# A change to a kernel

A Trainium2 kernel in raw Bass. Each change is traced through the code before it is run; then its result is given, and at the end why.

## The inputs

The reference program's inputs, by name, type and shape:

~~~text
L0_attn_x: float32 [8, 512, 128]
L0_attn_Wq: float32 [128, 128]
L0_attn_bq: float32 [128]
L0_attn_Wdown: float32 [128, 32]
L0_attn_bdown: float32 [32]
L0_attn_Wup: float32 [32, 256]
L0_attn_bup: float32 [256]
L0_attn_Wout: float32 [128, 128]
L0_attn_bout: float32 [128]
L0_ffn_ln1_weight: float32 [128]
L0_ffn_ln1_bias: float32 [128]
L0_ffn_ln2_weight: float32 [128]
L0_ffn_ln2_bias: float32 [128]
L0_ffn_qkv_weight: float32 [192, 128]
L0_ffn_proj_weight: float32 [128, 128]
L0_ffn_router_weight: float32 [128, 8]
L0_ffn_moe_w1: float32 [8, 128, 256]
L0_ffn_moe_w2: float32 [8, 256, 128]
~~~

## The kernel

This version passes the check below. Parts that the changes do not touch are left out, as marked.

~~~python
from contextlib import ExitStack
import numpy as np
import concourse.bass as bass
from concourse import mybir
F32 = mybir.dt.float32
BF16 = mybir.dt.bfloat16
U32 = mybir.dt.uint32
ALU = mybir.AluOpType
ACT = mybir.ActivationFunctionType
AX_X = mybir.AxisListType.X
P = 128
S, T, D = 8, 512, 128
TT = T // P
NT = S * TT
H, HD = 16, 8
LAT = 32
G, QH = 4, 4
GW = (QH + 2) * HD
QKV = G * GW
E, FF, TOPK = 8, 256, 2
FH = FF // P
CAP = int(np.ceil(S * T * TOPK / E * 1.25))
CT = CAP // P
SLOTS = E * CAP
EPS = 1e-5
# ... lines 26 to 32 stand in the diff
    expert_d = nc.dram_tensor("expert_rows", (SLOTS, D), F32, kind="Internal").ap()
    with ExitStack() as ctx:
        def sb(name, shape, dt=F32):
            return ctx.enter_context(nc.sbuf_tensor(name, shape, dt))
        def ps(name, shape, dt=F32):
            return ctx.enter_context(nc.psum_tensor(name, shape, dt))
        def sem(name):
            return ctx.enter_context(nc.semaphore(name))
        def room(of, at, *shape):
            n = int(np.prod(shape))
            names = [f"a{k}" for k in range(len(shape))]
            return of[:, at:at + n].rearrange(f"p ({' '.join(names)}) -> p {' '.join(names)}", **dict(zip(names, shape)))
        given = dict(identf=identf, ln1w=ln1w, ln1b=ln1b, wqkv=wqkv, wdown=wdown, bdown=bdown, wq=wq, bq=bq, ones1=ones1,
                     wupk=wupk, wupv=wupv, cos=cos, sin=sin, wproj=wproj, ln2w=ln2w, ln2b=ln2b, wrouter=wrouter,
                     wout=wout, bout=bout.partition_broadcast(P), rev8=rev8, ebase=ebase, dump=dump, tri=tri, allones=allones)
        sizes = dict(identf=[P, P], ln1w=[P, 1], ln1b=[P, 1], wqkv=[P, QKV], wdown=[P, LAT], bdown=[LAT, 1], wq=[P, D], bq=[1, D],
                     ones1=[1, P], wupk=[LAT + 1, D], wupv=[LAT + 1, D], cos=[P, TT * D], sin=[P, TT * D], wproj=[P, D],
                     ln2w=[P, 1], ln2b=[P, 1], wrouter=[P, E], wout=[P, D], bout=[P, D], rev8=[P, E], ebase=[P, E],
                     dump=[P, TOPK * NT], tri=[P, P], allones=[P, P])
        C = {n: sb("c_" + n, sizes[n], BF16 if n in ("tri", "allones") else F32) for n in given}
        xn_all = sb("xn_all", [P, S, TT, D])
        qkv_all = sb("qkv_all", [P, S, TT * QKV])
        qkv_t = qkv_all[:].rearrange("p s (a c) -> p s a c", a=TT)
        z2_all = qkv_all[:, :, 0:TT * D].rearrange("p s (a d) -> p s a d", a=TT)
        q_all = sb("q_all", [P, S, TT * D])
        k_all = sb("k_all", [P, S, TT * D])
# ... lines 59 to 64 stand in the diff
        ao = sb("ao", [P, 2, TT, D])
        stat = sb("stat", [P, NT, 6])
        mom = sb("mom", [P, 6, NT])
        eps = sb("eps", [P, 1])
        zeros = sb("zeros", [P, 1, D])
        flat = sb("flat", [P, 8 * CAP])
        zb = room(flat, 0, CHUNK, TT, D)
        xnb = room(flat, 0, 2, TT, D)
# ... lines 73 to 76 left out
        bT = room(flat, 6144, T)
        t1 = room(flat, 6656, 2, TT * D)
        t2 = room(flat, 7680, 2, TT * D)
        t3 = room(flat, 8704, 2, TT * D)
        turned_k = ((t1[:, 1], t2[:, 1]), (t3[:, 0], t3[:, 1]))
        xe = room(flat, 0, 2, CT, D)
        xeT = room(flat, 2 * CAP, CAP)
        hT = room(flat, 3 * CAP, FH, CAP)
# ... lines 85 to 94 stand in the diff
        sc = score[:, 0, 0:2 * S * S * QH].rearrange("p (l t s q) -> p l t s q", l=2, t=S, s=S)
        sc2 = score[:, 0, 2 * S * S * QH:].rearrange("p (l t s q) -> p l t s q", l=2, t=S, s=S)
        smax = hmax[:, 0, :].rearrange("p (l m) -> p l m", l=2)
# ... lines 98 to 106 stand in the diff
        gate_s = sb("gate_s", [P, 2, TOPK, TT])
        mask16 = sb("mask16", [P, NT, E], BF16)
        gather_at = sb("gather_at", [P, TOPK, NT], U32)
        scatter_at = sb("scatter_at", [P, TOPK, NT], U32)
        bank = [ps(f"bank{i}", [P, T]) for i in range(8)]
        names = """consts_in filled
            moments norm1 norm2 dev_done xnb_done zb_done xnT_ready xnT_done zT_ready lnT_done lat_ready lat_done
            bqkv_ready bqkv_done q_ready q_read k_ready k_done v_ready v_done q_done rope_q rope_k roped_k
# ... lines 115 to 127 stand in the diff
        def after(half, par):
            return (half, 1) if par == 0 else (half + 1, 0)
        def wait_past(eng, name, count):
            if not isinstance(count, int) or count > 0:
                eng.wait_ge(W[name] if isinstance(name, str) else name, count)
        def staggered(eng, first, second):
# ... lines 134 to 145 left out
        def in_pairs(eng, body):
            body(0, 0, False)
            body(0, 1, False)
            with eng.Fori(1, S // 2) as half:
                for par in range(2):
# ... lines 151 to 161 stand in the diff
                two_experts(2 * j + 1, 1)
                two_experts(2 * j + 2, 0)
# ... lines 164 to 169 stand in the diff
                i = eng.tensor_tensor(prodpv[:, lg, t, t:S], sc2[:, lg, t, t:S, :].unsqueeze(3).broadcast_to([P, S - t, QH, HD]),
                                      qkv_t[:, t, half, at:at + HD].unsqueeze(1).unsqueeze(1).broadcast_to([P, S - t, QH, HD]), ALU.mult)
            return i
        def qk_product(eng, dst, s, sp, a):
            at = slice(a * D, (a + 1) * D)
# ... lines 175 to 186 stand in the diff
                sp.dma_start(xn_all[:, s], x[s].rearrange("(a p) d -> p a d", p=P)).then_inc(x_in[s // CHUNK], 16)
            for n, src in given.items():
                sp.dma_start(C[n][:], src).then_inc(W["consts_in"], 16)
            sp.wait_ge(W["zero_done"], 1)
            for k in range(CT):
                sp.dma_start(slots_d[k * E * P:(k + 1) * E * P, :].rearrange("(p a) d -> p a d", p=P),
                             zeros[:].broadcast_to([P, E, D])).then_inc(W["zero_out"], 16)
            def load(half, par):
                e = ev(half, par)
                sp.dma_start(w1_sb[:, par], w1[e]).then_inc(w_in[par], 16)
                sp.dma_start(w2_sb[:, par], w2[e].rearrange("(f p) d -> p f d", p=P)).then_inc(w_in[par], 16)
# ... lines 198 to 204 stand in the diff
            sp.wait_ge(W["scattered"], 16 * NT * TOPK)
            load(0, 0)
            load(0, 1)
            with sp.Fori(0, E // 2 - 1) as half:
                for par in range(2):
                    store(half, par)
# ... lines 211 to 231 stand in the diff
            V.memset(zeros[:], 0.0).then_inc(W["zero_done"], 1)
            V.memset(eps[:], EPS)
            V.memset(latT[LAT:LAT + 1], 1.0)
            V.memset(sc, NEG).then_inc(W["filled"], 1)
# ... lines 236 to 247 left out
            def deviations(first, last, row, devs):
# ... lines 249 to 256 left out
                V.scalar_tensor_tensor(inv, dif, float(D // 4), sq, ALU.mult, ALU.add).then_inc(W["moments"], 1)
# ... lines 258 to 260 left out
            for c in range(2):
                first, last = c * CHUNK, (c + 1) * CHUNK
                dve.wait_ge(x_in[c], 16 * CHUNK)
# ... lines 264 to 281 left out
            def unit(half, par, steady):
                u = ev(half, par)
                some = steady or par
                for lg in range(2):
                    dve.wait_ge(W["qk_prod"], 2 * u + lg + 1)
# ... lines 287 to 290 left out
                V.tensor_reduce(smax, sc.rearrange("p l t s q -> p l (s q) t"), AX_X, ALU.max).then_inc(W["s_max"], 1)
# ... lines 292 to 294 left out
                V.tensor_tensor(sc2.rearrange("p l t s q -> p l t (s q)"), sc.rearrange("p l t s q -> p l t (s q)"),
                                smax.unsqueeze(2).broadcast_to([P, 2, S, S * QH]), ALU.subtract).then_inc(W["s_diff"], 1)
                dve.wait_ge(W["s_exp"], u + 1)
                V.tensor_reduce(ssum, sc2.rearrange("p l t s q -> p l (s q) t"), AX_X, ALU.add).then_inc(W["s_sum"], 1)
# ... lines 299 to 301 left out
                V.tensor_tensor(sc2.rearrange("p l t s q -> p l t (s q)"), sc2.rearrange("p l t s q -> p l t (s q)"),
                                ssum.unsqueeze(2).broadcast_to([P, 2, S, S * QH]), ALU.mult).then_inc(W["s_prob"], 1)
# ... lines 304 to 308 left out
            def rotated(half, par):
                s = ev(half, par)
                dve.wait_ge(W["rope_k"], s + 1)
                V.tensor_tensor(k_all[:, s, :], turned_k[par][0], turned_k[par][1], ALU.add).then_inc(W["roped_k"], 1)
            def residual(half, par, steady):
# ... lines 314 to 319 left out
                V.tensor_tensor(halves(t2[:, 0])[:, :, 1, :], halves(q)[:, :, 0, :], halves(C["sin"][:])[:, :, 1, :],
                                ALU.mult).then_inc(W["q_read"], 1)
                dve.wait_ge(W["proj_ready"], s + 1)
                V.tensor_tensor(xn_all[:, s], bank[2 + par][:].rearrange("p (a d) -> p a d", a=TT), xn_all[:, s], ALU.add).then_inc(W["h1_done"], 1)
                dve.wait_ge(W["q_read"], s + 1)
                V.tensor_tensor(q, t1[:, 0], t2[:, 0], ALU.add).then_inc(W["rope_q"], 1)
# ... lines 326 to 344 left out
            def keep_logits(half, par, steady):
                s = ev(half, par)
                dve.wait_ge(W["logit_ready"], s + 1)
                V.tensor_copy(logit[:].rearrange("p (s a) e -> p s (a e)", a=TT)[:, s, :], bank[6 + par][:, 0:TT * E]).then_inc(W["logit_kept"], 1)
            staggered(dve, third_norm, keep_logits)
            def step(ins):
                link("route", ins)
            lg = logit[:]
            full = lambda v: v[:].unsqueeze(2).broadcast_to([P, NT, E])
            each = lambda v: v[:].unsqueeze(1).broadcast_to([P, NT, E])
# ... lines 355 to 364 stand in the diff
            dve.wait_ge(W["route_exp"], 1)
            step(V.tensor_scalar(tmp1[:], gate[:, 1, :], 1.0, None, ALU.add))
            step(V.reciprocal(gate[:, 0, :], tmp1[:]))
            step(V.tensor_tensor(gate[:, 1, :], gate[:, 1, :], gate[:, 0, :], ALU.mult))
            V.tensor_tensor(mask16[:], onehot[:, 0], onehot[:, 1], ALU.add).then_inc(W["mask_done"], 1)
            dve.wait_ge(W["pos_ready"], 1)
            tot = bank[1][:, 0:NT * E].rearrange("p (n e) -> p n e", e=E)
            pos = bank[0][:, 0:NT * E].rearrange("p (n e) -> p n e", e=E)
            step(V.tensor_copy(cum[:, 0], tot))
            src, sh = 0, 1
            while sh < NT:
                step(V.tensor_copy(cum[:, 1 - src, 0:sh, :], cum[:, src, 0:sh, :]))
                step(V.tensor_tensor(cum[:, 1 - src, sh:, :], cum[:, src, sh:, :], cum[:, src, 0:NT - sh, :], ALU.add))
                src, sh = 1 - src, 2 * sh
            step(V.tensor_tensor(cum[:, src], cum[:, src], tot, ALU.subtract))
            step(V.tensor_tensor(cum[:, src], cum[:, src], pos, ALU.add))
            place, fits = cum[:, src], cum[:, 1 - src]
# ... lines 382 to 392 stand in the diff
                step(V.tensor_tensor(fit1[:], fit1[:], dmp, ALU.mult))
# ... lines 394 to 465 stand in the diff
                    s = ev(half, par)
                    V.tensor_copy(gate_s[:, par], gate[:].rearrange("p k (s a) -> p k s a", a=TT)[:, :, s, :]).then_inc(W["gate_in"], 1)
# ... lines 468 to 484 stand in the diff
            pe.wait_ge(W["consts_in"], n_consts)
            pe.wait_ge(W["filled"], 1)
            def transposes(dst, src):
                for a in range(TT):
                    i = M.transpose(dst[:, a * P:(a + 1) * P], src[:, a, :], C["identf"][:])
                return i
            def projected(dst, src, weight, width=D, stop=True):
                for a in range(TT):
                    i = M.matmul(dst[:, a * width:(a + 1) * width], src[:, a * P:(a + 1) * P], weight[:], start=True, stop=stop)
                return i
            def turn(s):
# ... lines 496 to 498 left out
                transposes(bank[s % 2], zb[:, s % CHUNK]).then_inc(W["zT_ready"], 1)
# ... lines 500 to 512 left out
            def turn_branch(half, par, steady):
# ... lines 514 to 517 left out
                transposes(bank[0], xnb[:, par]).then_inc(W["xnT_ready"], 1)
            def project_branch(half, par, steady):
                s = ev(half, par)
                later = steady or par
# ... lines 522 to 524 left out
                M.matmul(bank[4][0:LAT, :], C["wdown"][:], xnT[:, par, :], start=True, stop=True).then_inc(W["lat_ready"], 1)
                if later:
                    pe.wait_ge(W["q_done"], s)
                for a in range(TT):
                    dst = bank[5][:, a * D:(a + 1) * D]
# ... lines 530 to 535 left out
                projected(bank[6], latT[0:LAT + 1, par, :], C["wupk"]).then_inc(W["k_ready"], 1)
                if later:
                    pe.wait_ge(W["v_done"], s)
                projected(bank[7], latT[0:LAT + 1, par, :], C["wupv"]).then_inc(W["v_ready"], 1)
            def value_sums(half, par):
# ... lines 541 to 544 left out
                total = bank[1][:].rearrange("p (l s w) -> p l s w", l=2, s=S)
# ... lines 546 to 557 left out
            def turn_block(half, par, steady):
# ... lines 559 to 562 left out
                transposes(bank[par], aoc[:, par]).then_inc(W["bT_ready"], 1)
            def project_block(half, par, steady):
# ... lines 565 to 568 left out
                projected(bank[2 + par], bT, C["wproj"]).then_inc(W["proj_ready"], 1)
# ... lines 570 to 575 left out
            def turn_normed(half, par, steady):
# ... lines 577 to 580 left out
                transposes(bank[4 + par], zb[:, par]).then_inc(W["z2T_ready"], 1)
            def router(half, par, steady):
# ... lines 583 to 586 left out
                projected(bank[6 + par], lnT[:, par, :], C["wrouter"], E).then_inc(W["logit_ready"], 1)
            staggered(pe, turn_normed, router)
            pe.wait_ge(W["mask_done"], 1)
            mask = mask16[:].rearrange("p n e -> p (n e)")
            M.matmul(bank[0][:, 0:NT * E], C["tri"][:], mask, start=True, stop=True)
            M.matmul(bank[1][:, 0:NT * E], C["allones"][:], mask, start=True, stop=True).then_inc(W["pos_ready"], 1)
# ... lines 593 to 628 stand in the diff
            def deviation(first, last, row, links):
                act.wait_ge(W["moments"], links)
                v = mom[:, row + 1, first * TT:last * TT]
                A.activation(v, v, ACT.Sqrt, bias=eps[:], scale=1.0 / D).then_inc(W["dev_done"], 1)
# ... lines 633 to 635 left out
            def keep_block_qkv(s):
# ... lines 637 to 639 left out
                A.activation(lnT[:, s % 2, :], bank[s % 2][:], ACT.Identity, bias=C["ln1b"][:], scale=C["ln1w"][:]).then_inc(W["lnT_done"], 1)
# ... lines 641 to 658 left out
            def second_stage(half, par, steady):
# ... lines 660 to 662 left out
                A.copy(xnb[:, par], xn_all[:, s]).then_inc(W["xnb_done"], 1)
                act.wait_ge(W["s_diff"], s + 1)
                A.activation(sc2, sc2, ACT.Exp, scale=SCALE).then_inc(W["s_exp"], 1)
# ... lines 666 to 668 left out
                A.copy(xnT[:, par, :], bank[0][:]).then_inc(W["xnT_done"], 1)
# ... lines 670 to 674 left out
                A.activation(latT[0:LAT, par, :], bank[4][0:LAT, :], ACT.Identity, bias=C["bdown"][:]).then_inc(W["lat_done"], 1)
                act.wait_ge(W["q_ready"], s + 1)
                A.copy(q_all[:, s, :], bank[5][:]).then_inc(W["q_done"], 1)
                act.wait_ge(W["k_ready"], s + 1)
                A.copy(k_all[:, s, :], bank[6][:]).then_inc(W["k_done"], 1)
                act.wait_ge(W["v_ready"], s + 1)
                A.copy(v_all[:, s, :], bank[7][:]).then_inc(W["v_done"], 1)
            def keep_sums(half, par):
                u = ev(half, par)
                at = 2 * par * GW
                act.wait_ge(W["pv_ready"], u + 1)
                A.copy(qkv_t[:, :, half, at:at + 2 * GW].rearrange("p s (l w) -> p l s w", l=2)[:, :, :, 0:QH * HD],
                       bank[1][:].rearrange("p (l s w) -> p l s w", l=2, s=S)).then_inc(W["block_kept"], 1)
# ... lines 688 to 691 left out
            def copy_block(half, par, steady):
# ... lines 693 to 695 left out
                A.copy(aoc[:, par].rearrange("p a (g w) -> p a g w", g=G),
                       qkv_t[:, s].rearrange("p a (g w) -> p a g w", g=G)[:, :, :, 0:QH * HD]).then_inc(W["aoc_done"], 1)
            def keep_block(half, par, steady):
# ... lines 699 to 701 left out
                A.copy(bT, bank[par][:]).then_inc(W["bT_done"], 1)
# ... lines 703 to 705 left out
            def keep_rows(half, par, steady):
                s = ev(half, par)
                act.wait_ge(W["z2_done"], s + 1)
                A.copy(z2_all[:, s], zb[:, par]).then_inc(W["z2_kept"], 1)
            def keep_turned(half, par, steady):
# ... lines 711 to 714 left out
                A.activation(lnT[:, par, :], bank[4 + par][:], ACT.Identity, bias=C["ln2b"][:], scale=C["ln2w"][:]).then_inc(W["x2T_done"], 1)
            act.wait_ge(W["aoc_done"], S)
            staggered(act, keep_rows, keep_turned)
            act.wait_ge(W["diff_done"], 1)
            A.activation(gate[:, 1, :], tmp1[:], ACT.Exp).then_inc(W["route_exp"], 1)
# ... lines 720 to 751 stand in the diff
                s = ev(half, par)
                act.wait_ge(W["f_done"], s + 1)
                if steady:
                    act.wait_ge(W["gate_done"], s - 1)
                A.activation(gb[:, par], fb[:, par], ACT.Silu).then_inc(W["silu_done"], 1)
            in_pairs(act, silu)
        @block.gpsimd
        def _(pool):
            Q = nc.gpsimd
            halves = lambda v: v.rearrange("p (m two f) -> p m two f", two=2, f=HD // 2)
            pool.wait_ge(W["consts_in"], n_consts)
            def key_products(half, par):
                u = ev(half, par)
                for lg in range(2):
                    at = (2 * par + lg) * GW
                    if not isinstance(u, int) or u > 0:
                        pool.wait_ge(W["qk_score"], 2 * u - 1 + lg)
# ... lines 769 to 773 left out
            def own_values(half, par):
# ... lines 775 to 777 left out
                value_products(Q, half, par, 1).then_inc(W["pv_prod"], 1)
# ... lines 779 to 789 left out
            def rotate(half, par, steady):
# ... lines 791 to 795 left out
                Q.tensor_tensor(with_cos, k, C["cos"][:], ALU.mult)
                Q.tensor_tensor(halves(with_sin)[:, :, 0, :], halves(k)[:, :, 1, :], halves(C["sin"][:])[:, :, 0, :], ALU.mult)
                Q.tensor_tensor(halves(with_sin)[:, :, 1, :], halves(k)[:, :, 0, :], halves(C["sin"][:])[:, :, 1, :],
# ... lines 799 to 810 stand in the diff
            pool.wait_ge(W["v_done"], S)
            pool.wait_ge(W["zero_out"], 16 * CT)
            pool.wait_ge(W["index_done"], 1)
            pool.wait_ge(W["z2_kept"], S)
            for k in range(TOPK):
# ... lines 816 to 838 stand in the diff
           L0_ffn_proj_weight, L0_ffn_router_weight, L0_ffn_moe_w1, L0_ffn_moe_w2):
    import concourse.bacc as bacc
    import ml_dtypes
    from concourse.bass_utils import run_bass_kernel_spmd
    wup = np.concatenate([np.asarray(L0_attn_Wup), np.asarray(L0_attn_bup)[None]]).reshape(LAT + 1, H, 2, HD)
    col = lambda v: np.asarray(v).reshape(-1, 1)
    own = np.ascontiguousarray
# ... lines 846 to 850 left out
    arrays = dict(
        x=np.asarray(L0_attn_x), wq=np.asarray(L0_attn_Wq), bq=np.asarray(L0_attn_bq)[None], wdown=np.asarray(L0_attn_Wdown),
        bdown=col(L0_attn_bdown), wupk=own(wup[:, :, 0].reshape(LAT + 1, D)), wupv=own(wup[:, :, 1].transpose(0, 2, 1)).reshape(LAT + 1, D),
        wout=np.asarray(L0_attn_Wout), bout=np.asarray(L0_attn_bout),
# ... lines 855 to 858 left out
        identf=np.eye(P, dtype=np.float32), ones1=np.ones((1, P), np.float32),
        tri=np.triu(np.ones((P, P), np.float32), 1).astype(bf16), allones=np.ones((P, P), bf16),
        rev8=np.tile(np.arange(E, 0, -1, dtype=np.float32), (P, 1)),
# ... lines 862 to 870 left out
~~~

## The check

Each version is built for the chip and then run in the instruction-level simulator with its race detector on. The run must end, and the outputs must be finite and agree with the reference within bounds. A version can fail by a data race, a semaphore race, a deadlock, NaN or inf, wrong values, a read of memory that it has not written, or a refusal by the build. The simulator fills memory that was never written with NaN and refuses most reads of bytes that still belong to an earlier tile.

## Change 1, to the kernel above

~~~diff
--- before.py
+++ after.py
@@ -26,7 +26,9 @@
 SCALE = float(1.0 / np.sqrt(np.float32(HD)))
 NEG = -3.0e38
 CHUNK = S // 2
-HELPED = 2
+HELPED_QK = range(2, 7)
+HELPED_PV = range(2, 6)
+BANKS = 4
 def build(nc, x, wq, bq, wdown, bdown, wupk, wupv, wout, bout, ln1w, ln1b, ln2w, ln2b,
           wqkv, wproj, wrouter, w1, w2, cos, sin, identf, ones1, tri, allones, rev8, ebase, dump, out):
     slots_d = nc.dram_tensor("slot_rows", (SLOTS + S * T * TOPK, D), F32, kind="Internal").ap()
@@ -59,6 +61,7 @@
         v_all = sb("v_all", [P, S, TT * D])
         prodA = sb("prodA", [P, 2, 2048])
         prodB = sb("prodB", [P, 2, 2048])
+        prodC = sb("prodC", [P, 2, 2048])
         score = sb("score", [P, 2, TT * H * H])
         hmax = sb("hmax", [P, 2, TT * H])
         hsum = sb("hsum", [P, 2, TT * H])
@@ -85,10 +88,12 @@
         ye = room(flat, 5 * CAP, 2, CT, D)
         w1_sb = room(flat, 7 * CAP, 2, FF)
         w2_sb = room(flat, 7 * CAP + 2 * FF, 2, FH, D)
-        yg = room(flat, 0, 2, TT, TOPK, D)
-        fb = room(flat, 2048, 2, TT, D)
-        gb = room(flat, 3072, 2, TT, D)
-        xr = room(flat, 4096, 2, TT, D)
+        value_buf = [prodB[:, 0, :], prodB[:, 1, :], prodC[:, 0, :], prodC[:, 1, :]]
+        help_buf = qkv_all[:].rearrange("p s c -> p (s c)")[:, 0:H * H * HD]
+        yg = room(flat, 0, S, TT, TOPK, D)
+        fb = room(flat, 8192, 2, TT, D)
+        gb = room(flat, 9216, 2, TT, D)
+        xr = prodA[:].rearrange("p l (s a d) -> p (l s) a d", a=TT, d=D)
         aoT = sb("aoT", [P, T])
         prodqk = prodA[:].rearrange("p l (t s q d) -> p l t s q d", t=S, s=S, q=QH)
         prodpv = prodB[:].rearrange("p l (t s q d) -> p l t s q d", t=S, s=S, q=QH)
@@ -98,9 +103,9 @@
         ssum = hsum[:, 0, :].rearrange("p (l m) -> p l m", l=2)
         logit = sb("logit", [P, NT, E])
         best = sb("best", [P, TOPK, NT])
-        onehot = sb("onehot", [P, TOPK, NT, E])
-        cum = sb("cum", [P, 2, NT, E])
-        tmp8 = sb("tmp8", [P, NT, E])
+        onehot = room(prodC[:, 1, :], 3 * NT * E, TOPK, NT, E)
+        cum = room(prodC[:, 1, :], 0, 2, NT, E)
+        tmp8 = room(prodC[:, 1, :], 2 * NT * E, NT, E)
         tmp1 = sb("tmp1", [P, NT])
         fit1 = sb("fit1", [P, NT])
         gate = sb("gate", [P, TOPK, NT])
@@ -115,13 +120,13 @@
             qk_prod qk_score s_max s_diff s_exp s_sum s_rsum s_prob pv_own pv_prod pv_ready block_kept
             aoc_done bT_ready bT_done proj_ready h1_done z2_done z2_kept z2T_ready x2T_done logit_ready logit_kept
             route diff_done route_exp mask_done pos_ready index_done zero_done zero_out scattered
-            prod_done sum_done help_qk help_pv score_done row_max row_diff row_exp row_sum row_inv out_sum ao_done ao_ready aoT_done
+            prod_done sum_done help_qk help_pv score_done row_max row_diff row_exp row_sum row_inv value_prod value_sum ao_done ao_ready aoT_done
             attn_ready attn_done
-            xeT_ready xeT_done fc1_ready gelu_done fc2_ready ye_done
-            gate_in f_step f_done silu_done gate_done res_done""".split()
+            part_ready part_kept
+            tail_in gate_in f_step f_done silu_done gate_done res_done""".split()
         W = {n: sem(n) for n in names}
-        x_in, w_in, xe_in, ye_out, gathered, tail_in, y_out = ([sem(f"{n}{i}") for i in range(2)] for n in (
-            "x_in", "w_in", "xe_in", "ye_out", "gathered", "tail_in", "y_out"))
+        x_in, w_in, xe_in, ye_out, gathered, y_out = ([sem(f"{n}{i}") for i in range(2)] for n in (
+            "x_in", "w_in", "xe_in", "ye_out", "gathered", "y_out"))
         block = ctx.enter_context(nc.Block())
         def ev(half, par):
             return 2 * half + par
@@ -151,11 +156,13 @@
                     body(half, par, True)
         n_consts = 16 * len(given)
         chunks = [(i, min(T, CAP - i)) for i in range(0, CAP, T)]
+        PARTS = 3 + 3 * FH + 3
         def fourth(eng, expert, attention):
             def two_experts(half, par):
                 expert(half, 0)
                 expert(half, 1)
                 attention(half + 2, par)
+            attention(0, 0)
             attention(1, 1)
             two_experts(0, 0)
             with eng.Fori(0, E // 4 - 1) as j:
@@ -164,6 +171,8 @@
             two_experts(E // 2 - 1, 1)
             attention(S - 2, 0)
             attention(S - 1, 1)
+        def help_before(s, helped):
+            return min(max(s - helped.start, 0), len(helped)) if isinstance(s, int) else s - helped.start
         def value_products(eng, half, par, lg):
             at = (2 * par + lg) * GW + (QH + 1) * HD
             for t in range(S):
@@ -175,12 +184,12 @@
             return eng.tensor_tensor(dst.rearrange("p (h g d) -> p h g d", h=H, g=H),
                                      q_all[:, s, at].rearrange("p (h d) -> p h d", d=HD).unsqueeze(2).broadcast_to([P, H, H, HD]),
                                      k_all[:, s, at].rearrange("p (g d) -> p g d", d=HD).unsqueeze(1).broadcast_to([P, H, H, HD]), ALU.mult)
-        def pv_product(eng, dst, s, sp, a):
-            return eng.tensor_tensor(dst.rearrange("p (h d g) -> p h d g", h=H, g=H),
-                                     score[:, sp, a * H * H:(a + 1) * H * H].rearrange("p (h g) -> p h g", g=H).unsqueeze(2)
-                                     .broadcast_to([P, H, HD, H]),
-                                     v_all[:, s, a * D:(a + 1) * D].rearrange("p (d g) -> p d g", g=H).unsqueeze(1)
-                                     .broadcast_to([P, H, HD, H]), ALU.mult)
+        def pv_product(eng, s, sp, a):
+            return eng.tensor_tensor(value_buf[a].rearrange("p (g h d) -> p g h d", g=H, h=H),
+                                     score[:, sp, a * H * H:(a + 1) * H * H].rearrange("p (h g) -> p g h", g=H).unsqueeze(3)
+                                     .broadcast_to([P, H, H, HD]),
+                                     v_all[:, s, a * D:(a + 1) * D].rearrange("p (d g) -> p g d", g=H).unsqueeze(2)
+                                     .broadcast_to([P, H, H, HD]), ALU.mult)
         @block.sync
         def _(sp):
             for s in range(S):
@@ -198,7 +207,7 @@
                 sp.dma_start(xe[:, par], slots_d[bass.ds(e * CAP, CAP), :].rearrange("(a p) d -> p a d", p=P)).then_inc(xe_in[par], 16)
             def store(half, par):
                 e = ev(half, par)
-                sp.wait_ge(W["ye_done"], 3 * (e + 1))
+                sp.wait_ge(W["part_kept"], PARTS * (e + 1))
                 sp.dma_start(expert_d[bass.ds(e * CAP, CAP), :].rearrange("(a p) d -> p a d", p=P), ye[:, par]).then_inc(ye_out[par], 16)
             sp.wait_ge(W["index_done"], 1)
             sp.wait_ge(W["z2_kept"], S)
@@ -211,21 +220,15 @@
                     load(half + 1, par)
             store(E // 2 - 1, 0)
             store(E // 2 - 1, 1)
-            def residual_in(half, par):
-                sp.dma_start(xr[:, par], x[ev(half, par)].rearrange("(a p) d -> p a d", p=P)).then_inc(tail_in[par], 16)
-            def result_out(half, par):
-                s = ev(half, par)
-                sp.wait_ge(W["res_done"], s + 1)
-                sp.dma_start(out[s].rearrange("(a p) d -> p a d", p=P), xr[:, par]).then_inc(y_out[par], 16)
-                sp.wait_ge(y_out[par], 16 * (half + 1))
-            residual_in(0, 0)
-            residual_in(0, 1)
-            with sp.Fori(0, S // 2 - 1) as half:
+            sp.wait_ge(W["score_done"], S)
+            sp.dma_start(xr, x.rearrange("s (a p) d -> p (s a) d", p=P).rearrange("p (s a) d -> p s a d", a=TT)).then_inc(W["tail_in"], 16)
+            with sp.Fori(0, S // 2) as half:
                 for par in range(2):
-                    result_out(half, par)
-                    residual_in(half + 1, par)
-            result_out(S // 2 - 1, 0)
-            result_out(S // 2 - 1, 1)
+                    s = ev(half, par)
+                    sp.wait_ge(W["res_done"], s + 1)
+                    sp.dma_start(out[s].rearrange("(a p) d -> p a d", p=P), xr[:, s]).then_inc(y_out[par], 16)
+            for par in range(2):
+                sp.wait_ge(y_out[par], 16 * (S // 2))
         @block.vector
         def _(dve):
             V = nc.vector
@@ -355,10 +358,10 @@
             dve.wait_ge(W["logit_kept"], S)
             for k in range(TOPK):
                 step(V.tensor_reduce(best[:, k, :], lg, AX_X, ALU.max))
-                step(V.tensor_tensor(tmp8[:], lg, best[:, k, :].unsqueeze(2).broadcast_to([P, NT, E]), ALU.is_equal))
-                step(V.tensor_tensor(tmp8[:], tmp8[:], each(C["rev8"]), ALU.mult))
-                step(V.tensor_reduce(tmp1[:], tmp8[:], AX_X, ALU.max))
-                step(V.tensor_tensor(onehot[:, k], tmp8[:], full(tmp1), ALU.is_equal))
+                step(V.tensor_tensor(tmp8, lg, best[:, k, :].unsqueeze(2).broadcast_to([P, NT, E]), ALU.is_equal))
+                step(V.tensor_tensor(tmp8, tmp8, each(C["rev8"]), ALU.mult))
+                step(V.tensor_reduce(tmp1[:], tmp8, AX_X, ALU.max))
+                step(V.tensor_tensor(onehot[:, k], tmp8, full(tmp1), ALU.is_equal))
                 if k == 0:
                     step(V.scalar_tensor_tensor(lg, onehot[:, 0], NEG, lg, ALU.mult, ALU.add))
             V.tensor_tensor(tmp1[:], best[:, 1, :], best[:, 0, :], ALU.subtract).then_inc(W["diff_done"], 1)
@@ -382,11 +385,11 @@
             step(V.tensor_scalar(fits, place, float(CAP), None, ALU.is_lt))
             step(V.tensor_tensor(place, place, each(C["ebase"]), ALU.add))
             for k in range(TOPK):
-                step(V.tensor_tensor(tmp8[:], onehot[:, k], fits, ALU.mult))
-                step(V.tensor_reduce(fit1[:], tmp8[:], AX_X, ALU.add))
+                step(V.tensor_tensor(tmp8, onehot[:, k], fits, ALU.mult))
+                step(V.tensor_reduce(fit1[:], tmp8, AX_X, ALU.add))
                 step(V.tensor_tensor(gate[:, k, :], gate[:, k, :], fit1[:], ALU.mult))
-                step(V.tensor_tensor(tmp8[:], tmp8[:], place, ALU.mult))
-                step(V.tensor_reduce(tmp1[:], tmp8[:], AX_X, ALU.add))
+                step(V.tensor_tensor(tmp8, tmp8, place, ALU.mult))
+                step(V.tensor_reduce(tmp1[:], tmp8, AX_X, ALU.add))
                 step(V.tensor_copy(gather_at[:, k, :], tmp1[:]))
                 dmp = C["dump"][:].rearrange("p (k n) -> p k n", k=TOPK)[:, k, :]
                 step(V.tensor_tensor(tmp1[:], tmp1[:], dmp, ALU.add))
@@ -394,72 +397,86 @@
                 step(V.tensor_tensor(tmp1[:], tmp1[:], fit1[:], ALU.subtract))
                 step(V.tensor_copy(scatter_at[:, k, :], tmp1[:]))
             V.tensor_copy(fit1[:], tmp1[:]).then_inc(W["index_done"], 1)
-            def multiply_add(done, call, s, sp, helped, kind):
+            def scores(s, sp, made, helped):
                 own = TT - 1 if helped else TT
                 def total(a):
-                    src = prodA[:, a % 2, :] if a < own else prodB[:, 0 if kind == "qk" else 1, :]
                     if a < own:
-                        dve.wait_ge(W["prod_done"], done + a + 1)
+                        dve.wait_ge(W["prod_done"], made + a + 1)
+                        src = prodA[:, a % 2, :]
                     else:
-                        dve.wait_ge(W["help_qk" if kind == "qk" else "help_pv"], s - HELPED + 1)
-                    if kind == "qk":
-                        return V.tensor_reduce(score[:, sp, a * H * H:(a + 1) * H * H], src.rearrange("p (m d) -> p m d", d=HD), AX_X, ALU.add)
-                    return V.tensor_reduce(ao[:, sp, a, :], src.rearrange("p (m g) -> p m g", g=H), AX_X, ALU.add)
-                mult = qk_product if kind == "qk" else pv_product
-                if not isinstance(call, int) or call > 0:
-                    dve.wait_ge(W["sum_done"], (TT - 1) * call)
+                        dve.wait_ge(W["help_qk"], help_before(s, HELPED_QK) + 1)
+                        src = help_buf
+                    return V.tensor_reduce(score[:, sp, a * H * H:(a + 1) * H * H], src.rearrange("p (m d) -> p m d", d=HD), AX_X, ALU.add)
+                wait_past(dve, "sum_done", (TT - 1) * s)
+                wait_past(dve, "score_done", s)
                 for a in range(own):
                     if a >= 2:
                         total(a - 2).then_inc(W["sum_done"], 1)
-                        dve.wait_ge(W["sum_done"], (TT - 1) * call + a - 1)
-                    mult(V, prodA[:, a % 2, :], s, sp, a).then_inc(W["prod_done"], 1)
+                        dve.wait_ge(W["sum_done"], (TT - 1) * s + a - 1)
+                    qk_product(V, prodA[:, a % 2, :], s, sp, a).then_inc(W["prod_done"], 1)
                 for a in range(own - 2, TT - 1):
                     total(a).then_inc(W["sum_done"], 1)
-                total(TT - 1).then_inc(W["score_done" if kind == "qk" else "out_sum"], 1)
+                total(TT - 1).then_inc(W["score_done"], 1)
             rows = lambda v: v.rearrange("p (m g) -> p m g", g=H)
-            over = lambda v: v.unsqueeze(2).broadcast_to([P, TT * H, H])
-            def batch(half, par, s, done, helped, more, more_helped):
+            def normalize(s, par):
+                dve.wait_ge(W["value_sum"], s + 1)
+                if not isinstance(s, int) or s >= 2:
+                    dve.wait_ge(W["ao_ready"], s - 1)
+                V.tensor_tensor(ao[:, par].rearrange("p a (h d) -> p (a h) d", d=HD), bank[7][:].rearrange("p (m d) -> p m d", d=HD),
+                                hsum[:, par, :].unsqueeze(2).broadcast_to([P, TT * H, HD]), ALU.mult).then_inc(W["ao_done"], 1)
+            def branch_out(s):
+                dve.wait_ge(W["attn_ready"], s + 1)
+                V.tensor_tensor(q_all[:, s, :].rearrange("p (a d) -> p a d", a=TT), bank[4][:].rearrange("p (a d) -> p a d", a=TT),
+                                C["bout"][:].unsqueeze(1).broadcast_to([P, TT, D]), ALU.add).then_inc(W["attn_done"], 1)
+            def batch(par, s, helped, made_qk, helped_qk, made_pv):
+                later = lambda n: not isinstance(s, int) or s >= n
                 dve.wait_ge(W["score_done"], s + 1)
                 V.tensor_reduce(hmax[:, par, :], rows(score[:, par]), AX_X, ALU.max).then_inc(W["row_max"], 1)
                 dve.wait_ge(W["row_max"], s + 1)
-                V.tensor_tensor(rows(score[:, par]), rows(score[:, par]), over(hmax[:, par, :]), ALU.subtract).then_inc(W["row_diff"], 1)
-                if more:
-                    if not isinstance(s, int) or s >= 1:
-                        wait_past(dve, "out_sum", s)
-                    multiply_add(done, 2 * s + 1, s + 1, 1 - par, more_helped, "qk")
-                    done = done + (TT - 1 if more_helped else TT)
-                if not isinstance(s, int) or s >= 1:
-                    wait_past(dve, "attn_ready", s)
-                    V.tensor_tensor(q_all[:, s - 1, :].rearrange("p (a d) -> p a d", a=TT), bank[7][:].rearrange("p (a d) -> p a d", a=TT),
-                                    C["bout"][:].unsqueeze(1).broadcast_to([P, TT, D]), ALU.add).then_inc(W["attn_done"], 1)
+                V.tensor_tensor(rows(score[:, par]), rows(score[:, par]), hmax[:, par, :].unsqueeze(2).broadcast_to([P, TT * H, H]),
+                                ALU.subtract).then_inc(W["row_diff"], 1)
+                if made_qk is not None:
+                    if later(1):
+                        dve.wait_ge(W["value_prod"], made_pv)
+                    if later(HELPED_PV.start + 1):
+                        dve.wait_ge(W["help_pv"], help_before(s, HELPED_PV))
+                    scores(s + 1, 1 - par, made_qk, helped_qk)
+                if later(2):
+                    branch_out(s - 2)
+                if later(1):
+                    normalize(s - 1, 1 - par)
                 dve.wait_ge(W["row_exp"], s + 1)
+                if later(2):
+                    dve.wait_ge(W["ao_done"], s - 1)
                 V.tensor_reduce(hsum[:, par, :], rows(score[:, par]), AX_X, ALU.add).then_inc(W["row_sum"], 1)
                 dve.wait_ge(W["row_sum"], s + 1)
                 V.reciprocal(hsum[:, par, :], hsum[:, par, :]).then_inc(W["row_inv"], 1)
+                if later(1):
+                    dve.wait_ge(W["value_sum"], s)
+                for a in range(TT - 1 if helped else TT):
+                    pv_product(V, s, par, a).then_inc(W["value_prod"], 1)
                 dve.wait_ge(W["row_inv"], s + 1)
-                if not isinstance(s, int) or s >= 2:
-                    dve.wait_ge(W["ao_ready"], s - 1)
-                if more:
-                    dve.wait_ge(W["score_done"], s + 2)
-                multiply_add(done, 2 * s + 2 if more else 2 * S - 1, s, par, helped, "pv")
-                dve.wait_ge(W["out_sum"], s + 1)
-                o = ao[:, par].rearrange("p a (h d) -> p (a h) d", d=HD)
-                V.tensor_tensor(o, o, hsum[:, par, :].unsqueeze(2).broadcast_to([P, TT * H, HD]), ALU.mult).then_inc(W["ao_done"], 1)
+            def made(s, helped):
+                return TT * s - help_before(s, helped)
             dve.wait_ge(W["roped_k"], S)
             dve.wait_ge(W["rope_q"], S)
             dve.wait_ge(W["v_done"], S)
-            multiply_add(0, 0, 0, 0, False, "qk")
-            batch(0, 0, 0, 4, False, True, False)
-            batch(0, 1, 1, 12, False, True, True)
-            with dve.Fori(1, S // 2 - 1) as half:
-                for par in range(2):
-                    s = ev(half, par)
-                    batch(half, par, s, 6 * s + 7, True, True, True)
-            batch(S // 2 - 1, 0, S - 2, 6 * (S - 2) + 7, True, True, True)
-            batch(S // 2 - 1, 1, S - 1, 6 * (S - 1) + 7, True, False, False)
-            dve.wait_ge(W["attn_ready"], S)
-            V.tensor_tensor(q_all[:, S - 1, :].rearrange("p (a d) -> p a d", a=TT), bank[7][:].rearrange("p (a d) -> p a d", a=TT),
-                            C["bout"][:].unsqueeze(1).broadcast_to([P, TT, D]), ALU.add).then_inc(W["attn_done"], 1)
+            scores(0, 0, 0, False)
+            def fixed(s):
+                batch(s % 2, s, s in HELPED_PV, made(s + 1, HELPED_QK) if s + 1 < S else None, s + 1 in HELPED_QK, made(s, HELPED_PV))
+            fixed(0)
+            fixed(1)
+            fixed(2)
+            with dve.Fori(1, S // 2 - 2) as half:
+                for par in (1, 0):
+                    s = 2 * half + 2 - par
+                    batch(par, s, True, made(s + 1, HELPED_QK), True, made(s, HELPED_PV))
+            fixed(S - 3)
+            fixed(S - 2)
+            fixed(S - 1)
+            branch_out(S - 2)
+            normalize(S - 1, 1)
+            branch_out(S - 1)
             dve.wait_ge(W["attn_done"], S)
             with dve.Fori(0, S // 2) as half:
                 for par in range(2):
@@ -468,17 +485,17 @@
                     dve.wait_ge(W["gate_in"], s + 1)
                     dve.wait_ge(gathered[par], 16 * TT * TOPK * (half + 1))
                     for a in range(TT):
-                        i = V.scalar_tensor_tensor(fb[:, par, a, :], yg[:, par, a, 0, :], gate_s[:, par, 0, a:a + 1], xn_all[:, s, a, :], ALU.mult, ALU.add)
+                        i = V.scalar_tensor_tensor(fb[:, par, a, :], yg[:, s, a, 0, :], gate_s[:, par, 0, a:a + 1], xn_all[:, s, a, :], ALU.mult, ALU.add)
                     i.then_inc(W["f_step"], 1)
                     dve.wait_ge(W["f_step"], s + 1)
                     for a in range(TT):
-                        i = V.scalar_tensor_tensor(fb[:, par, a, :], yg[:, par, a, 1, :], gate_s[:, par, 1, a:a + 1], fb[:, par, a, :], ALU.mult, ALU.add)
+                        i = V.scalar_tensor_tensor(fb[:, par, a, :], yg[:, s, a, 1, :], gate_s[:, par, 1, a:a + 1], fb[:, par, a, :], ALU.mult, ALU.add)
                     i.then_inc(W["f_done"], 1)
                     dve.wait_ge(W["silu_done"], s + 1)
                     V.tensor_tensor(gb[:, par].rearrange("p a d -> p (a d)"), gb[:, par].rearrange("p a d -> p (a d)"), q_all[:, s, :], ALU.mult).then_inc(W["gate_done"], 1)
                     dve.wait_ge(W["gate_done"], s + 1)
-                    dve.wait_ge(tail_in[par], 16 * (half + 1))
-                    V.tensor_tensor(xr[:, par], xr[:, par], gb[:, par], ALU.add).then_inc(W["res_done"], 1)
+                    dve.wait_ge(W["tail_in"], 16)
+                    V.tensor_tensor(xr[:, s], xr[:, s], gb[:, par], ALU.add).then_inc(W["res_done"], 1)
         @block.tensor
         def _(pe):
             M = nc.tensor
@@ -593,36 +610,61 @@
             pe.wait_ge(W["index_done"], 1)
             def expert(half, par):
                 e = ev(half, par)
+                def free(k):
+                    if not isinstance(e, int) or PARTS * e + k >= BANKS:
+                        pe.wait_ge(W["part_kept"], PARTS * e + k - BANKS + 1)
+                    return bank[k % BANKS]
                 pe.wait_ge(xe_in[par], 16 * (half + 1))
                 pe.wait_ge(w_in[par], 32 * (half + 1))
-                wait_past(pe, "gelu_done", 6 * e)
                 for q in range(3):
+                    dst = free(q)
                     for a in range(4 * q, min(4 * q + 4, CT)):
-                        i = M.transpose(bank[q][:, (a % 4) * P:(a % 4 + 1) * P], xe[:, par, a, :], C["identf"][:])
-                    i.then_inc(W["xeT_ready"], 1)
-                wait_past(pe, "ye_done", 3 * e)
+                        i = M.transpose(dst[:, (a % 4) * P:(a % 4 + 1) * P], xe[:, par, a, :], C["identf"][:])
+                    i.then_inc(W["part_ready"], 1)
                 for f in range(FH):
                     for m, (at, n) in enumerate(chunks):
-                        k = 3 * f + m
-                        pe.wait_ge(W["xeT_done"], 3 * e + m + 1)
-                        M.matmul(bank[(3 + k) % 6][:, 0:n], w1_sb[:, par, f * P:(f + 1) * P], xeT[:, at:at + n],
-                                 start=True, stop=True).then_inc(W["fc1_ready"], 1)
-                pe.wait_ge(W["gelu_done"], 6 * e + 6)
+                        dst = free(3 + 3 * f + m)
+                        pe.wait_ge(W["part_kept"], PARTS * e + m + 1)
+                        M.matmul(dst[:, 0:n], w1_sb[:, par, f * P:(f + 1) * P], xeT[:, at:at + n],
+                                 start=True, stop=True).then_inc(W["part_ready"], 1)
                 for q in range(3):
+                    dst = free(3 + 3 * FH + q)
+                    pe.wait_ge(W["part_kept"], PARTS * e + 3 + 3 * (FH - 1) + q + 1)
                     for a in range(4 * q, min(4 * q + 4, CT)):
                         for f in range(FH):
-                            i = M.matmul(bank[3 + q][:, (a % 4) * P:(a % 4 + 1) * P], hT[:, f, a * P:(a + 1) * P],
+                            i = M.matmul(dst[:, (a % 4) * P:(a % 4 + 1) * P], hT[:, f, a * P:(a + 1) * P],
                                          w2_sb[:, par, f, :], start=(f == 0), stop=(f == FH - 1))
-                    i.then_inc(W["fc2_ready"], 1)
-            def attention_out(s, par):
+                    i.then_inc(W["part_ready"], 1)
+            def turn_out(s, par):
                 pe.wait_ge(W["ao_done"], s + 1)
-                wait_past(pe, "aoT_done", s)
-                transposes(bank[6], ao[:, par]).then_inc(W["ao_ready"], 1)
+                wait_past(pe, "attn_done", s)
+                transposes(bank[4], ao[:, par]).then_inc(W["ao_ready"], 1)
+            def project_out(s):
                 pe.wait_ge(W["aoT_done"], s + 1)
-                wait_past(pe, "attn_done", s)
-                projected(bank[7], aoT, C["wout"]).then_inc(W["attn_ready"], 1)
-            fourth(pe, expert, lambda s, par: attention_out(s - 1, 1 - par))
-            attention_out(S - 1, 1)
+                projected(bank[4], aoT, C["wout"]).then_inc(W["attn_ready"], 1)
+            def sum_values(s, tiles):
+                wait_past(pe, "ao_done", s)
+                for a in tiles:
+                    alone = isinstance(s, int) and s not in HELPED_PV
+                    if a == TT - 1 and not alone:
+                        pe.wait_ge(W["help_pv"], help_before(s, HELPED_PV) + 1)
+                    else:
+                        pe.wait_ge(W["value_prod"], TT * s - help_before(s, HELPED_PV) + a + 1)
+                    for g in range(H):
+                        i = M.matmul(bank[7][:, a * D:(a + 1) * D], C["identf"][:], value_buf[a][:, g * D:(g + 1) * D],
+                                     start=(g == 0), stop=(g == H - 1))
+                return i
+            def attention(s, par):
+                later = not isinstance(s, int) or s >= 1
+                if later:
+                    turn_out(s - 1, 1 - par)
+                sum_values(s, (0, 1))
+                if later:
+                    project_out(s - 1)
+                sum_values(s, (2, 3)).then_inc(W["value_sum"], 1)
+            fourth(pe, expert, attention)
+            turn_out(S - 1, 1)
+            project_out(S - 1)
         @block.scalar
         def _(act):
             A = nc.scalar
@@ -720,32 +762,30 @@
             act.wait_ge(W["index_done"], 1)
             def expert(half, par):
                 e = ev(half, par)
-                wait_past(act, "fc1_ready", 6 * e)
+                wait_past(act, "part_ready", PARTS * e)
                 for m, (at, n) in enumerate(chunks):
-                    act.wait_ge(W["xeT_ready"], 3 * e + m + 1)
-                    A.activation(xeT[:, at:at + n], bank[m][:, 0:n], ACT.Identity, bias=C["ln2b"][:], scale=C["ln2w"][:]).then_inc(W["xeT_done"], 1)
-                wait_past(act, "fc2_ready", 3 * e)
+                    act.wait_ge(W["part_ready"], PARTS * e + m + 1)
+                    A.activation(xeT[:, at:at + n], bank[m % BANKS][:, 0:n], ACT.Identity, bias=C["ln2b"][:], scale=C["ln2w"][:]).then_inc(W["part_kept"], 1)
                 for f in range(FH):
                     for m, (at, n) in enumerate(chunks):
-                        k = 3 * f + m
-                        act.wait_ge(W["fc1_ready"], 6 * e + k + 1)
-                        A.activation(hT[:, f, at:at + n], bank[(3 + k) % 6][:, 0:n], ACT.Gelu_apprx_tanh).then_inc(W["gelu_done"], 1)
+                        k = 3 + 3 * f + m
+                        act.wait_ge(W["part_ready"], PARTS * e + k + 1)
+                        A.activation(hT[:, f, at:at + n], bank[k % BANKS][:, 0:n], ACT.Gelu_apprx_tanh).then_inc(W["part_kept"], 1)
                 wait_past(act, ye_out[par], 16 * half)
                 for q in range(3):
+                    k = 3 + 3 * FH + q
                     n = min(4, CT - 4 * q)
-                    act.wait_ge(W["fc2_ready"], 3 * e + q + 1)
-                    A.copy(ye[:, par, 4 * q:4 * q + n, :], bank[3 + q][:, 0:n * D].rearrange("p (a d) -> p a d", d=D)).then_inc(W["ye_done"], 1)
-            def exponentials(s, par):
-                act.wait_ge(W["row_diff"], s + 1)
-                A.activation(score[:, par, :], score[:, par, :], ACT.Exp, scale=SCALE).then_inc(W["row_exp"], 1)
+                    act.wait_ge(W["part_ready"], PARTS * e + k + 1)
+                    A.copy(ye[:, par, 4 * q:4 * q + n, :], bank[k % BANKS][:, 0:n * D].rearrange("p (a d) -> p a d", d=D)).then_inc(W["part_kept"], 1)
             def keep_attention(s):
                 act.wait_ge(W["ao_ready"], s + 1)
                 wait_past(act, "attn_ready", s)
-                A.copy(aoT[:], bank[6][:]).then_inc(W["aoT_done"], 1)
+                A.copy(aoT[:], bank[4][:]).then_inc(W["aoT_done"], 1)
             def attention(s, par):
-                exponentials(s, par)
-                keep_attention(s - 1)
-            exponentials(0, 0)
+                act.wait_ge(W["row_diff"], s + 1)
+                A.activation(score[:, par, :], score[:, par, :], ACT.Exp, scale=SCALE).then_inc(W["row_exp"], 1)
+                if not isinstance(s, int) or s >= 1:
+                    keep_attention(s - 1)
             fourth(act, expert, attention)
             keep_attention(S - 1)
             def silu(half, par, steady):
@@ -799,12 +839,12 @@
                                 ALU.mult).then_inc(W["rope_k"], 1)
             in_pairs(pool, rotate)
             def help_scores(s, par):
-                wait_past(pool, "score_done", s)
-                qk_product(Q, prodB[:, 0, :], s, par, TT - 1).then_inc(W["help_qk"], 1)
+                pool.wait_ge(W["score_done"], s)
+                qk_product(Q, help_buf, s, par, TT - 1).then_inc(W["help_qk"], 1)
             def help_values(s, par):
+                pool.wait_ge(W["value_sum"], s)
                 pool.wait_ge(W["row_exp"], s + 1)
-                wait_past(pool, "out_sum", s)
-                pv_product(Q, prodB[:, 1, :], s, par, TT - 1).then_inc(W["help_pv"], 1)
+                pv_product(Q, s, par, TT - 1).then_inc(W["help_pv"], 1)
             pool.wait_ge(W["pv_ready"], S)
             pool.wait_ge(W["roped_k"], S)
             pool.wait_ge(W["rope_q"], S)
@@ -816,23 +856,26 @@
                 for n in range(NT):
                     Q.indirect_dma_start(slots_d, bass.IndirectOffsetOnAxis(ap=scatter_at[:, k, n:n + 1], axis=0),
                                          z2_all[:, n // TT, n % TT, :], None).then_inc(W["scattered"], 16)
-            help_scores(HELPED, 0)
-            with pool.Fori(1, S // 2 - 1) as half:
-                for par in range(2):
-                    help_scores(ev(half, par) + 1, 1 - par)
-                    help_values(ev(half, par), par)
-            help_scores(S - 1, 1)
-            help_values(S - 2, 0)
-            help_values(S - 1, 1)
+            pool.wait_ge(W["scattered"], 16 * NT * TOPK)
+            help_scores(2, 0)
+            help_scores(3, 1)
+            help_values(2, 0)
+            with pool.Fori(1, S // 2 - 2) as half:
+                for par in (1, 0):
+                    s = 2 * half + 2 - par
+                    help_scores(s + 1, 1 - par)
+                    help_values(s, par)
+            help_scores(S - 2, 0)
+            help_values(S - 3, 1)
             for par in range(2):
                 pool.wait_ge(ye_out[par], 16 * (E // 2))
             for s in range(S):
                 if s >= 2:
-                    pool.wait_ge(W["f_done"], s - 1)
+                    pool.wait_ge(gathered[s % 2], 16 * TT * TOPK * (s // 2))
                 for a in range(TT):
                     for k in range(TOPK):
                         n = s * TT + a
-                        Q.indirect_dma_start(yg[:, s % 2, a, k, :], None, expert_d,
+                        Q.indirect_dma_start(yg[:, s, a, k, :], None, expert_d,
                                              bass.IndirectOffsetOnAxis(ap=gather_at[:, k, n:n + 1], axis=0)).then_inc(gathered[s % 2], 16)
 def kernel(L0_attn_x, L0_attn_Wq, L0_attn_bq, L0_attn_Wdown, L0_attn_bdown, L0_attn_Wup, L0_attn_bup, L0_attn_Wout,
            L0_attn_bout, L0_ffn_ln1_weight, L0_ffn_ln1_bias, L0_ffn_ln2_weight, L0_ffn_ln2_bias, L0_ffn_qkv_weight,
~~~

### Trace

1. The hunks in order.
 - Constants: `HELPED_QK` = 2..6, `HELPED_PV` = 2..5, `BANKS = 4`.
 - `prodC` added. `value_buf` is four 2048-wide tiles in prodB and prodC. `help_buf` is the first 2048 words of `qkv_all`. `yg` holds all S blocks, `fb`/`gb` move to 8192/9216, `xr` moves onto `prodA`.
 - `onehot`, `cum`, `tmp8` move into `prodC[:, 1]`.
 - Semaphores: `part_ready`/`part_kept` replace six names, `value_prod`/`value_sum` replace `out_sum`, `tail_in` becomes single.
 - `fourth` gains `attention(0, 0)`; `pv_product` is laid out g-major.
 - SP: one residual load, and stores without a wait on `y_out` between them.
 - Vector: `scores`, `normalize`, `branch_out`, `batch` rewritten; tail indices change.
 - TensorE: experts rotate over banks 0-3, attention uses bank 4 and sums values in bank 7. ScalarE matches. Pool: a wait on `scattered`, new helper schedule, gather throttle.

2. Space, in bytes per partition. Constants 10484, xn_all 16384, qkv_all 24576, q/k/v 49152, prodA/B/C 49152, score 8192, hmax and hsum 1024, ao 4096, stat/mom/eps/zeros 2052, flat 40960, aoT 2048, logit and best 1280, tmp1/fit1/gate/gate_s 576, mask16 and the two index tensors 1024. The sum is 211000. The Trainium skill's SBUF page gives about 208 KiB usable, so about 1,800 remain. The unprinted lines 73-76 fall exactly where flat has 4096 free words (2048 to 6144) for xnT, lnT, latT and aoc. Small padding on about 45 tensors fits too, though the margin is thin.

3. Inside the views: yg takes 8·4·2·128 = 8192 words, fb ends at 9216, gb at 10240 = 8·CAP. cum is 0..512, tmp8 512..768, onehot 768..1280 of 2048. xr is 2·4 blocks of 512 = 4096 words of prodA. All are in range.

4. Are routing scratch bytes overwritten early? `value_buf[3]` is first written by Vector in batch(0), after the routing chain on that engine; Pool writes it only for s=2..5, after `index_done`. Closed. prodB's earlier reader, TensorE's `value_sums`, precedes the router matmuls that Vector awaited through `pos_ready`.

5. `help_buf` lies over z2_all, which the scatter DMAs read. `pool.wait_ge(W["scattered"], 16 * NT * TOPK)` stands before `help_scores(2, 0)`, and that is the full count. Reuse: help_scores(3) waits `score_done` 3, after Vector reduced block 2's tile. Closed.

6. Score counts. made(s) for QK: 0, 4, 8, 11, 14, 17, 20, 23. Blocks 0, 1, 7 have four own products, blocks 2..6 three. The counts agree. Each call adds three `sum_done`: own=4 gives totals 0,1 then 2; own=3 gives total 0 then 1,2. prodA slot 1's last read is covered by `wait_past(dve, "score_done", s)`. `help_qk` waits run 1..5, and Pool makes blocks 2,3,4,5,6.

7. Value counts. made(s) for PV: 0, 4, 8, 11, 14, 17, 20, 24. Block 2 waits TensorE-side for 9, 10, 11, then `help_pv` 1; block 5 for 18, 19, 20, then 4; block 6 for 21..24. Vector emits 3 for blocks 2..5 and 4 otherwise. The Vector and Pool loops run half=1 only, giving s=3 then s=4.

8. Can scores(s+1) overwrite scores still read by PV of s-1? Batch waits `value_prod` made_pv, all Vector products through s-1, and from s=3 `help_pv` of s-2: at s=3, 1, which is block 2's help; at s=6, 4. Batch(s-1) already waited for its `row_exp` and `row_sum`. Closed.

9. Value tiles: Vector waits `value_sum` s and Pool the same, so TensorE has finished s-1. Bank 7: TensorE waits `ao_done` s before writing, Vector waits `value_sum` s+1 before reading. Each 128-column group starts only after the prior group ended, so clearing the bank's written-bits loses no open sum. Layout: the product is [g, h, d], the identity matmul accumulates over g and leaves [h, d], which `normalize` scales by hsum per h.

10. hsum[par] is overwritten only past `ao_done` s-1. ao[par] waits `ao_ready` s-1. Bank 4: transpose, ScalarE copy (`aoT_done`), projection, Vector read (`attn_done`); `turn_out` waits `attn_done` s. Every handoff of the shared bank has a wait.

11. Is there a cycle? Batch(1) needs help_qk 1, which needs scatters and score_done 2 from batch(0). TensorE attention(1) needs ao_done 1 from `normalize(0)`, which needs value_sum 1 from attention(0). Batch(2) branches on attn_ready 1, made in attention(1); its row_exp 3 comes after two experts, whose engines do not wait on it. Pool's order help 2, 3, values 2, help 4, values 3 meets batch(3)'s need of help_pv 1 before help_qk 3. At the end branch_out(6) gives attn_done 7, normalize(7) gives ao_done 8, then turn_out(7), copy, project_out(7), branch_out(7). No cycle.

12. Experts: 12 parts, a multiple of 4, so banks repeat. Part 3 of expert 1 waits part_kept 12, part 0 waits 9, which frees bank 0 (part 8). fc1 chunk m waits 12e+m+1; fc2 part q waits 12e+7+q, the Gelu of f=1, chunk q. ScalarE waits part_ready 12e before overwriting xeT, which also covers hT. SP stores at 12(e+1); ye reuse waits `ye_out`. Expert 7 behaves alike.

13. Tail. xr is loaded after score_done 8; block 7's last reduces of prodA are earlier or that very one, and the queue is in order. The merge of s and a in x is legal because T·D = 4·P·D. Gathers write yg only after both ye_out reach 64, so expert buffers are idle. Gather s waits for s-2's full 128·(s//2), so no later DMA meets Vector's wait. Output DMAs share y_out but the only wait is the full 64; xr blocks are distinct.

14. Legality: Pool touches only SBUF; Vector's PSUM operations have one PSUM input; TT patterns are [P,16,16,8]. Expressions such as `TT * s - help_before(...)` subtract two expressions, ordinary enough. No printed line uses a removed name.

15. No fault is found. The riskiest new access is Pool's write of `help_buf` over scattered rows, closed by the `scattered` wait; the tightest item is space, under by about 1.8 KiB. A pass is forecast.

Verdict before the run: it passes the check (chance of passing: 84 in 100).

### Result

The version passed the check.

## Why change 1 passed

A near version failed with a semaphore race:

~~~text
SemaphoreRace: DVE (I-5451) waits for semaphore $192 gathered0 >= 128, which can be met by Pool (I-5145) (incremented it to 16), Pool (I-5148) (incremented it to 32), Pool (I-5151) (incremented it to 48), Pool (I-5154) (incremented it to 64), Pool (I-5157) (incremented it to 80), Pool (I-5160) (incremented it to 96), Pool (I-5163) (incremented it to 112), Pool (I-5166) (incremented it to 128) and also by Pool (I-5289) (incremented it to 400), Pool (I-5292) (incremented it to 416), Pool (I-5295) (incremented it to 432), Pool (I-5298) (incremented it to 448), Pool (I-5301) (incremented it to 464), Pool (I-5304) (incremented it to 480), Pool (I-5307) (incremented it to 496), Pool (I-5310) (incr [cut]
~~~

From that version to this one:

~~~diff
--- before.py
+++ after.py
@@ -871,4 +871,6 @@
                 pool.wait_ge(ye_out[par], 16 * (E // 2))
             for s in range(S):
+                if s >= 2:
+                    pool.wait_ge(gathered[s % 2], 16 * TT * TOPK * (s // 2))
                 for a in range(TT):
                     for k in range(TOPK):
~~~

The easiest place to break is the gather throttle at the end of Pool's stream. `yg` now has a slot per block, so the old `pool.wait_ge(W["f_done"], s - 1)` is no longer needed to protect the bytes. It also kept counts apart: `f_done` s-1 comes after Vector has passed its `gathered` wait for block s-2. The change replaces it with `pool.wait_ge(gathered[s % 2], 16 * TT * TOPK * (s // 2))`.

Each block adds 8 DMAs of 16, that is 128. Blocks 0, 2, 4 and 6 share `gathered0`, and Vector waits for 128·(half+1). With the line, block 2 is issued only once the count is 128, block 4 at 256, block 6 at 384, so only the intended block can complete a wait.

The near version lacks exactly that wait. The message says Vector's `gathered0 >= 128` can be met by block 0's increments (16 to 128) and also by ones from 400 on, which by count are block 6's.

The deciding rule is in the message, and the Trainium skill's DMA page agrees: with two DMAs in flight on one semaphore, the later one's engine completions can fill the count before the earlier has landed. The near version was not run on a chip, so harm there rests on that page.

The trace in hindsight. Step 13 decided it: "Gather s waits for s-2's full 128·(s//2), so no later DMA meets Vector's wait", which is the line the near version lacks. Step 2's "about 45 tensors" is a low count: the printed code allocates 24 constants and 27 other SBUF tensors, 51 in all. Recounted and agreeing: 211000 bytes with about 1,800 left, the product counts up to 23 and 24, 12 parts per expert. Step 15 named `help_buf` as the riskiest access; that is a real overlap, closed by the `scattered` wait, but no printed run shows the kernel without that wait. Step 2's content of flat rests on left-out lines 73-76, and its padding allowance was a guess; the build settles that the tensors fit. The pass also settles step 11's wait order and step 14's expressions.

To carry over. When a buffer gets a slot per block and its reuse wait is dropped, check whether that wait also kept DMAs of different blocks from counting on one shared semaphore at once.
